# A change to a kernel

A Trainium2 kernel in raw Bass. Each change is traced through the code before it is run; then its result is given, and at the end why.

## The inputs

From the reference program:

~~~python
kernel_name = 'mk_seq_postln_d1_jaxref_r4_00c25b'
~~~

The reference program's inputs, by name, type and shape:

~~~text
L0_attn_hidden_states: float32 [8, 1024, 256]
L0_attn_Wq: float32 [256, 256]
L0_attn_bq: float32 [256]
L0_attn_Wk: float32 [256, 256]
L0_attn_bk: float32 [256]
L0_attn_Wv: float32 [256, 256]
L0_attn_bv: float32 [256]
L0_attn_Wo: float32 [256, 256]
L0_attn_bo: float32 [256]
L0_attn_gru_const: float32 [1, 16, 1, 1]
L0_attn_gru_W: float32 [8, 16]
L0_attn_gru_b: float32 [8]
L0_attn_rel_embed: float32 [80, 16]
L0_ffn_Wr: float32 [8, 256]
L0_ffn_W1: float32 [8, 256, 1024]
L0_ffn_b1: float32 [8, 1024]
L0_ffn_W2: float32 [8, 1024, 256]
L0_ffn_b2: float32 [8, 256]
L0_ffn_fw1: float32 [256, 1024]
L0_ffn_fb1: float32 [1024]
L0_ffn_fw2: float32 [1024, 256]
L0_ffn_fb2: float32 [256]
~~~

## The kernel

This version passes the check below. Parts that the changes do not touch are left out, as marked.

~~~python
import math
from contextlib import ExitStack
import numpy as np
import concourse.bass as bass
from concourse import mybir
P = 128
F32 = mybir.dt.float32
BF16 = mybir.dt.bfloat16
I32 = mybir.dt.int32
U32 = mybir.dt.uint32
ALU = mybir.AluOpType
ACT = mybir.ActivationFunctionType
AX = mybir.AxisListType
B, N, E = 8, 1024, 256
H, D = 16, 16
T = B * N
EC = E // P
HQ = 4
NI = N // P
NB, MAXD = 80, 200
NEG, POS = NB // 2 - 1, NB - 1
EPS = 1e-5
NE, TOPK, HID = 8, 2, 1024
CAP = max(int(1.25 * (T * TOPK / NE)), 4)
TT = T // P
RT = 256
SLOTS = NE * CAP
SPARE = SLOTS + T
ROWS = SPARE + RT
HC = HID // P
XW = E + 4
NETS = NE + 1
NTILE = (T * TOPK + NETS * (RT - 1)) // RT
FILL = 7
PIECES_Q = (0, 0, 1, 0, 2, 1)
PIECES_K = (0, 1, 0, 2, 0, 1)
def buckets(rel):
# ... lines 38 to 42 left out
    return (rel > 0) * nb + np.where(a < nb // 2, a, big)
REACH = int(max(r for r in range(N) if buckets(np.array(-r)) != NEG)) + 1
BAND = 2 * REACH + P - 2
LINE = BAND + P - 1
LO = REACH - 1
assert LO < 2 * P and BAND - LO < 3 * P
def shape_constants():
    v = (np.arange(LINE) - LO - (P - 1))[::-1]
    c = {"c_onehot": (np.arange(NB)[:, None] == buckets(v)[None, :]).astype(np.float32)}
    hd, hj = np.arange(P) // D, np.arange(P) // NI
    c["c_mask_hj"] = np.stack([(hd[:, None] + 8 * k == hj[None, :]) for k in range(EC)]).astype(np.float32)
    c["c_mask_h"] = np.stack([(hd[:, None] + 8 * k == np.arange(H)[None, :]) for k in range(EC)]).astype(np.float32)
    j, i = (np.arange(P) % NI)[:, None], np.arange(NI)[None, :]
    c["c_far"] = np.stack([j - i <= -2, j - i >= 2]).astype(np.float32)
    ind = np.zeros((32, N), np.float32)
# ... lines 58 to 63 stand in the diff
    c["c_token"] = (np.arange(TT)[None, :] * P + np.arange(P)[:, None]).astype(np.float32)
    c["c_tile"] = np.broadcast_to(np.arange(NTILE, dtype=np.float32), (P, NTILE))
    c["c_level"] = np.broadcast_to(np.arange(T // RT, dtype=np.float32) * RT, (P, T // RT))
    c["c_first"] = np.broadcast_to(np.arange(NETS, dtype=np.float32) * CAP, (P, NETS))
    c["c_step"] = np.broadcast_to(np.array([CAP] * NE + [T], np.float32), (P, NETS))
    fill = np.zeros((P, 2, XW), np.float32)
    fill[:, :, XW - 1] = T + np.arange(2)[None, :] * P + np.arange(P)[:, None]
    c["c_fill"] = fill.reshape(P, 2 * XW)
    c["c_before"] = (np.arange(P)[:, None] < np.arange(P)[None, :]).astype(np.float32)
    return c
def layer(nc, a, out):
    es = ExitStack()
    def dram(name, shape, dt):
        return nc.dram_tensor(name, shape, dt, kind="Internal").ap()
    line_d = dram("line_d", [H, LINE], F32)
    slab_d = dram("slab_d", [P, H, BAND], F32)
    q_d = dram("q_d", [3, B, E, N], BF16)
    k_d = dram("k_d", [3, B, E, N], BF16)
# ... lines 82 to 87 stand in the diff
    with es:
        def sem(name):
            return es.enter_context(nc.semaphore(name))
        def keep(name, shape, dt=F32):
            return es.enter_context(nc.sbuf_tensor(name, shape, dt))
        ident = keep("ident", [P, P])
# ... lines 94 to 100 stand in the diff
        merge(nc, a, ot_d, xg_d, acc_d, filled, ident, net_f, net_i, row_i)
        ffn(nc, a, xg_d, acc_d, ident, net_f, net_i, row_i)
        combine(nc, a, acc_d, out)
def project(nc, a, line_d, slab_d, fill, ident, q_d, k_d, far_d, v_d, gate_d):
    HT = N // 2
    NU = 4
    NS = NU + 1
    STORES = NS + 1
    with ExitStack() as es:
        def sb(name, shape, dt=F32):
            return es.enter_context(nc.sbuf_tensor(name, shape, dt))
        def sem(name):
            return es.enter_context(nc.semaphore(name))
# ... lines 114 to 116 left out
        falling = sb("falling", [P, H, BAND])
        slab = sb("slab", [P, H, BAND])
        ends = sb("ends", [P, 2, H])
        far_ends = sb("far_ends", [P, 2])
        far_mask = sb("far_mask", [P, 2, NI])
        far_t = sb("far_t", [P, NI])
        far_c = sb("far_c", [P, NI])
# ... lines 124 to 144 left out
        vt = sb("vt", [P, 2, 4, H, 2 * D])
# ... lines 146 to 149 left out
        pu = es.enter_context(nc.psum_tensor("pu", [P, 4, 512], F32))
        pv = es.enter_context(nc.psum_tensor("pv", [P, 2, 2, E], F32))
        pg = es.enter_context(nc.psum_tensor("pg", [P, 4, 2, H], F32))
# ... lines 153 to 174 left out
        def _(sp):
# ... lines 176 to 182 left out
            def store(b, s):
                t0 = s * HT
                sp.wait_ge(low_done, (2 * b + s + 1) * NS)
                for u in range(NU):
                    rows = slice((u % 2) * P, (u % 2 + 1) * P)
                    sp.dma_start((q_d, k_d)[u // 2][:, bass.ds(b, 1), rows, t0:t0 + HT].rearrange("s o p n -> p (s o) n"), parts[:, s, u]).then_inc(stored[s], 16)
                sp.dma_start(far_d[:, bass.ds(b, 1), :, t0:t0 + HT].rearrange("s o p n -> p (s o) n"), parts[:, s, NU]).then_inc(stored[s], 16)
                sp.wait_ge(v_read, (2 * b + s + 1) * 4)
                sp.dma_start(v_d[bass.ds(b * N + t0, HT), :].rearrange("(k p) n -> p k n", p=P),
                             vt[:, s].rearrange("p k h d -> p k (h d)")).then_inc(stored[s], 16)
                sp.wait_ge(slab_ready, 2 * (2 * b + s + 1))
                sp.dma_start(slab_d[:, bass.ds(2 * b + s, 1), :], slab[:, bass.ds(2 * b + s, 1), :]).then_inc(slab_stored, 16)
                if s == 1:
                    sp.wait_ge(gtok_done, 2 * b + 2)
                    sp.dma_start(gate_d[bass.ds(b, 1)].rearrange("o p n -> p (o n)"), gtok[:].rearrange("p a i h -> p (a i h)")).then_inc(g_stored, 16)
# ... lines 198 to 219 left out
        def _(pool):
# ... lines 221 to 228 left out
        def _(pe):
# ... lines 230 to 235 left out
            with pe.Fori(0, B) as b:
                for s in range(2):
                    h = 2 * b + s
                    pe.wait_ge(x_loaded[s], 16 * (b + 1))
                    for u in range(NU + 2):
# ... lines 241 to 247 left out
                        for c in range(EC):
                            mm = pe.matmul(pu[:, u % 4, :], w[:, c, :], xt[:, s, c, :], start=c == 0, stop=c == EC - 1)
                        mm.then_inc(unit_done, 1)
                    pe.wait_ge(v_read, 4 * h)
                    for t in range(4):
                        for c in range(EC):
                            mm = pe.matmul(pv[:, t // 2, t % 2, :], xt[:, s, c, t * P:(t + 1) * P], w_v[:, c, :], start=c == 0, stop=c == EC - 1)
# ... lines 255 to 257 left out
                    for t in range(4):
                        for c in range(EC):
                            mm = pe.matmul(pg[:, t].rearrange("p g h -> p (g h)"), xt[:, s, c, t * P:(t + 1) * P],
# ... lines 261 to 263 left out
        def _(act):
            act.wait_ge(loaded, 16 * len(weights))
            act.wait_ge(gates_set, 1)
            with act.Fori(0, B) as b:
                for s in range(2):
# ... lines 269 to 273 left out
                    for u in range(NU):
                        act.wait_ge(qk_full, h * NU + u + 1)
                        act.activation(parts[:, s, u, 0, :], full[:, u, :], ACT.Copy).then_inc(high_done, 1)
# ... lines 277 to 280 left out
                    for g in range(2):
                        act.wait_ge(unit_done, h * (NU + 2) + NU + g + 1)
                        act.activation(sig[:, g, :], pu[:, g, :], ACT.Sigmoid, bias=gate_bs[:, g:g + 1]).then_inc(sig_done, 1)
                    act.wait_ge(gl_done[s], b + 1)
                    act.wait_ge(g_step, 2 * h)
                    for g in range(2):
                        act.activation(gsig[:, g], pg[:, :, g, :], ACT.Sigmoid, bias=gate_bs[:, g:g + 1]).then_inc(gl_read, 1)
                    act.wait_ge(far_full, h + 1)
                    act.activation(parts[:, s, NU, 0, :], full[:, NU, :], ACT.Copy).then_inc(high_done, 1)
                    middle(NU)
        @block.vector
        def _(dve):
# ... lines 293 to 296 left out
            dve.tensor_reduce(wsum[:], gw[:], AX.X, ALU.add).then_inc(summed, 1)
# ... lines 298 to 302 left out
            dve.tensor_scalar(far_t[:], far_mask[:, 0, :], far_ends[:, 0:1], None, ALU.mult).then_inc(far_part, 1)
            dve.wait_ge(far_part, 1)
            dve.scalar_tensor_tensor(out=far_c[:], in0=far_mask[:, 1, :], scalar=far_ends[:, 1:2], in1=far_t[:],
                                     op0=ALU.mult, op1=ALU.add).then_inc(gates_set, 1)
# ... lines 307 to 309 left out
            for b in range(B):
                for s in range(2):
                    h = 2 * b + s
                    def rest_of(u):
                        dve.wait_ge(high_done, h * NS + u + 1)
                        dve.tensor_tensor(rest[:, u, :], full[:, u, :], parts[:, s, u, 0, :], ALU.subtract).then_inc(rest_done, 1)
                    dve.wait_ge(low_done, h * NS)
                    for u in range(NU):
                        dve.wait_ge(unit_done, h * (NU + 2) + u + 1)
                        scale = 1.0 / math.sqrt(D) if u < 2 else 1.0
                        dve.tensor_scalar(full[:, u, :], pu[:, u, :], b_qk[:, u // 2, u % 2:u % 2 + 1], scale, ALU.add, ALU.mult).then_inc(qk_full, 1)
                        if u > 0:
                            rest_of(u - 1)
                    rest_of(NU - 1)
                    dve.wait_ge(stored[s], 16 * STORES * b)
                    for t in range(4):
                        dve.wait_ge(v_done, 2 * h + t // 2 + 1)
                        dve.tensor_tensor(vt[:, s, t, :, 0:D], pv[:, t // 2, t % 2, :].rearrange("p (h d) -> p h d", d=D),
                                          b_v[:].rearrange("p (h d) -> p h d", d=D), ALU.add).then_inc(v_read, 1)
                    dve.wait_ge(sig_done, 2 * h + 2)
                    dve.tensor_scalar(gmix[:], sig[:, 1, :], gc_hj[:, 0:1], -1.0, ALU.mult, ALU.add).then_inc(mix_step, 1)
                    dve.wait_ge(mix_step, 2 * h + 1)
                    dve.tensor_tensor(gout[:], sig[:, 0, :], gmix[:], ALU.mult).then_inc(mix_step, 1)
                    dve.wait_ge(mix_step, 2 * h + 2)
                    for i in range(4):
                        ins = dve.tensor_scalar(full[:, NU, i * P:(i + 1) * P], gout[:, i * P:(i + 1) * P], 2.0,
                                                far_c[:, 4 * s + i:4 * s + i + 1], ALU.add, ALU.mult)
                    ins.then_inc(far_full, 1)
                    dve.wait_ge(gl_read, 2 * h + 2)
                    dve.tensor_tensor(gt1[:], gsig[:, 1], gc_h[:].rearrange("p (o h) -> p o h", o=1).to_broadcast([P, 4, H]), ALU.mult).then_inc(g_step, 1)
                    dve.wait_ge(g_step, 2 * h + 1)
                    dve.scalar_tensor_tensor(out=gt2[:], in0=gt1[:], scalar=-1.0, in1=gsig[:, 0], op0=ALU.add, op1=ALU.mult).then_inc(g_step, 1)
# ... lines 342 to 344 left out
                    for i in range(4):
                        ins = dve.tensor_scalar(gtok[:, :, 4 * s + i, :], gt2[:, i, :].rearrange("p (a h) -> p a h", h=4), 2.0, None, ALU.add)
                    ins.then_inc(gtok_done, 1)
                    rest_of(NU)
                    dve.wait_ge(slab_loaded, 16 * H)
                    dve.tensor_copy(slab[:, h, :], falling[:, h, ::-1]).then_inc(slab_turned, 1)
                    dve.wait_ge(slab_turned, h + 1)
                    for n, (lo, hi) in enumerate(((0, LO - P), (LO + 2 * P, BAND))):
# ... lines 353 to 613 stand in the diff
    TC, NB = 4, 3
    NCH = TT // TC
    PT = max(PARTS)
    ENDS = [sum(PARTS[:q + 1]) for q in range(len(PARTS))]
    TOP = [t + 7 for t in ENDS]
    SLOTS_N = TOP[-1] + NETS + 2
    LAST = len(PARTS) - 1
    with ExitStack() as es:
        def sb(name, shape, dt=F32):
            return es.enter_context(nc.sbuf_tensor("m_" + name, shape, dt))
        def sem(name):
            return es.enter_context(nc.semaphore("m_" + name))
        w_o = sb("w_o", [P, HQ, E])
        w_r = sb("w_r", [P, EC, NE])
        otl = sb("otl", [P, NB, HQ, TC * P])
        xr = sb("xr", [P, NB, TC, E])
        x1s = sb("x1s", [P, TT, XW])
# ... lines 631 to 637 left out
        lz, pr, oh1, oh2, tmp, taken, sel = (sb("r_" + n, [P, PT, NE]) for n in ("lz", "pr", "oh1", "oh2", "tmp", "taken", "sel"))
# ... lines 639 to 646 left out
        at = sb("at", [P, NETS])
# ... lines 648 to 650 left out
        level = sb("level", [P, T // RT])
        region = sb("region", [P, NETS])
        more = sb("more", [P, NETS, T // RT])
# ... lines 654 to 659 left out
        before = sb("before", [P, P])
        all1 = sb("all1", [P, P])
        slot_s = sb("slot_s", [P, TT, TOPK], U32)
        py = es.enter_context(nc.psum_tensor("m_py", [P, 3, 512], F32))
        px = es.enter_context(nc.psum_tensor("m_px", [P, 2, 512], F32))
        pl = es.enter_context(nc.psum_tensor("m_pl", [P, 2, 512], F32))
        pp = es.enter_context(nc.psum_tensor("m_pp", [P, 512], F32))
        loaded, w_zero = sem("loaded"), sem("w_zero")
        in_ready = [sem(f"in_ready{k}") for k in range(NB)]
# ... lines 669 to 671 left out
        step, shifted, exped, elig_done, counted, top_done, slots_done = (
            sem(n) for n in ("step", "shifted", "exped", "elig_done", "counted", "top_done", "slots_done"))
# ... lines 674 to 679 left out
        LOADS = len(consts) + 5
# ... lines 681 to 685 left out
        def _(sp):
# ... lines 687 to 704 left out
        def _(pool):
# ... lines 706 to 720 left out
        def _(pe):
# ... lines 722 to 726 left out
            def project_out(n):
# ... lines 728 to 732 left out
                for g in range(HQ):
                    mm = pe.matmul(py[:, n % 3, 0:E], otl[:, c % NB, g, t * P:(t + 1) * P], w_o[:, g, :], start=g == 0, stop=g == HQ - 1)
                mm.then_inc(y_done, 1)
            def turn(n):
                pe.wait_ge(x1_done, n + 1)
                if n >= 2:
                    pe.wait_ge(turned_out, n - 1)
                for k in range(EC):
                    mm = pe.transpose(px[:, n % 2, k * P:(k + 1) * P], x1s[:, n, k * P:(k + 1) * P], ident[:])
                mm.then_inc(turned, 1)
            def score(n):
# ... lines 744 to 747 left out
                for k in range(EC):
                    mm = pe.matmul(pl[:, q % 2, (n - begin(q)) * NE:(n - begin(q) + 1) * NE], x1t[:, n % 2, k * P:(k + 1) * P], w_r[:, k, :],
# ... lines 750 to 919 left out
def ffn(nc, a, xg_d, acc_d, ident, net_f, net_i, row_i):
    NROW = 4
    NX = 4
    KB = RT // P
    with ExitStack() as es:
        def sb(name, shape, dt=F32):
            return es.enter_context(nc.sbuf_tensor("f_" + name, shape, dt))
        def sem(name):
            return es.enter_context(nc.semaphore("f_" + name))
# ... lines 929 to 936 left out
        part = sb("part", [P, KB])
        wgt = sb("wgt", [P, NROW, KB])
        ids = sb("ids", [P, NROW, KB], U32)
        px = es.enter_context(nc.psum_tensor("f_px", [P, EC, 512], F32))
        ph = es.enter_context(nc.psum_tensor("f_ph", [P, 4, 512], F32))
        py = es.enter_context(nc.psum_tensor("f_py", [P, KB, 512], F32))
# ... lines 943 to 973 left out
            def turn(t):
                n = t % NX
                pe.wait_ge(x_in[n], (t // NX + 1) * 16)
                if t >= 1:
                    pe.wait_ge(out0, t)
                    pe.wait_ge(out1, t)
                for c in range(EC):
                    for k in range(KB):
                        mm = pe.transpose(px[:, c, k * P:(k + 1) * P], xin[:, n, k, c * P:(c + 1) * P], ident[:])
                mm.then_inc(turned, 1)
# ... lines 984 to 1089 left out
        def sb(name, shape, dt=F32):
            return es.enter_context(nc.sbuf_tensor("c_" + name, shape, dt))
        def sem(name):
            return es.enter_context(nc.semaphore("c_" + name))
        NBUF, G = 4, 4
        NG = TT // G
# ... lines 1096 to 1121 left out
            def store(g):
                act.wait_ge(res_done, (g + 1) * G)
                act.dma_start(rows(out, g), res[:, g % NBUF]).then_inc(stored[g % NBUF], 16)
# ... lines 1125 to 1193 left out
~~~

## The check

Each version is built for the chip and then run in the instruction-level simulator with its race detector on. The run must end, and the outputs must be finite and agree with the reference within bounds. A version can fail by a data race, a semaphore race, a deadlock, NaN or inf, wrong values, a read of memory that it has not written, or a refusal by the build. The simulator fills memory that was never written with NaN and refuses most reads of bytes that still belong to an earlier tile.

## Change 1, to the kernel above

~~~diff
--- before.py
+++ after.py
@@ -58,6 +58,7 @@
     for s in range(3):
         for b in range(NI):
             ind[8 * s + b, b * P:(b + 1) * P] = 1
+    ind[24:27] = 1
     c["c_ind"] = ind
     c["c_ident"] = np.eye(P, dtype=np.float32)
     c["c_order"] = np.broadcast_to(np.arange(NE, dtype=np.float32) - NE, (P, NE))
@@ -82,6 +83,8 @@
     far_d = dram("far_d", [3, B, P, N], BF16)
     v_d = dram("v_d", [T, 2 * E], F32)
     gate_d = dram("gate_d", [B, P, P], F32)
+    neg_d = dram("neg_d", [2, 3, 16, P], BF16)
+    rc_d = dram("rc_d", [2, 4, N // 2], F32)
     ot_d = dram("ot_d", [HQ, B, P, N], F32)
     xg_d = dram("xg_d", [ROWS, XW], F32)
     acc_d = dram("acc_d", [T + RT, E], F32)
@@ -94,7 +97,7 @@
         fill = keep("fill", [P, 2 * XW])
         filled = sem("filled")
         project(nc, a, line_d, slab_d, fill, ident, q_d, k_d, far_d, v_d, gate_d)
-        attend(nc, a, q_d, k_d, far_d, v_d, gate_d, slab_d, ot_d, ident, xg_d, acc_d, fill, filled)
+        attend(nc, a, q_d, k_d, far_d, v_d, gate_d, slab_d, neg_d, rc_d, ot_d, ident, xg_d, acc_d, fill, filled)
         net_f = keep("net_f", [P, NTILE])
         net_i = keep("net_i", [P, NTILE], I32)
         row_i = keep("row_i", [P, NTILE], I32)
@@ -353,261 +356,375 @@
                         dve.tensor_scalar(slab[:, h, lo:hi], slab[:, h, lo:hi], ends[:, n, h:h + 1], None, ALU.subtract).then_inc(slab_ready, 1)
 SIDE = (NI - 1) * P - LO
 WIDE = SIDE + N + LO
+NU = HQ * B
+NR = 16
+NH = 2 * NU
+NX = NH * NR
+NEAR_A = (((0, 1), (0, 1), (0, 1, 2), (1, 2, 3)), ((4, 5, 6), (4, 5, 6), (4, 5), (5, 6)))
+NEAR_B = (((2,), (2, 3), (3, 4), (5, 4)), ((2, 3), (7, 3), (6, 7), (7,)))
+NEAR_AV = (((1, 0, 4), (2, 0, 2), (2, 2, 2), (0, 0, 3), (3, 1, 3), (4, 2, 2), (5, 3, 1)),
+           ((6, 0, 4), (5, 0, 2), (5, 2, 2), (7, 1, 3), (4, 0, 3), (3, 0, 2), (2, 0, 1)))
+FAR = ((((6, 0, 4),), ((7, 0, 4),), ((5, 0, 3), (3, 0, 1)), ((4, 0, 2), (0, 3, 1))),
+       (((1, 0, 4),), ((0, 0, 4),), ((2, 1, 3), (4, 3, 1)), ((3, 2, 2), (7, 0, 1))))
+NF = 4 * len(FAR[0])
+FAR_AV = (((0, 6, 0, 2, 0), (0, 6, 2, 2, 2), (1, 7, 0, 2, 0), (1, 7, 2, 2, 2), (2, 5, 0, 3, 0), (2, 3, 0, 1, 3), (3, 4, 0, 2, 0), (3, 0, 3, 1, 2)),
+          ((0, 1, 0, 2, 0), (0, 1, 2, 2, 2), (1, 0, 0, 2, 0), (1, 0, 2, 2, 2), (2, 2, 1, 3, 0), (2, 4, 3, 1, 3), (3, 3, 2, 2, 0), (3, 7, 0, 1, 2)))
+NEAR_N = len(NEAR_AV[0])
+AV_N = NEAR_N + len(FAR_AV[0])
+FAR_AT, AV_AT, RAW_AT, INV_AT, END_AT = 6, 10, 25, 29, 35
+assert REACH <= 2 * P and NF == NR and AV_N < NR
 def window(i):
     return SIDE - (i * P - LO)
-def attend(nc, a, q_d, k_d, far_d, v_d, gate_d, slab_d, ot_d, ident, xg_d, acc_d, fill, filled):
-    R = NI * 4
-    STEPS = 4
-    BODIES = B // STEPS
+def place(s, j, c):
+    if s == 0:
+        return 4 * j + c if j < 4 else 14 + c if j == 4 else 3
+    return 4 * (j - 4) + c if j >= 4 else 16 + c if j == 3 else 3
+def attend(nc, a, q_d, k_d, far_d, v_d, gate_d, slab_d, neg_d, rc_d, ot_d, ident, xg_d, acc_d, fill, filled):
+    NG, NFB = 2, 3
     with ExitStack() as es:
         def sb(name, shape, dt=F32):
             return es.enter_context(nc.sbuf_tensor(name, shape, dt))
         def sem(name):
-            return es.enter_context(nc.semaphore(name))
+            return es.enter_context(nc.semaphore("a_" + name))
         qs = [sb(f"qs{k}", [P, 4, N], BF16) for k in range(2)]
         ks = [sb(f"ks{k}", [P, 4, N], BF16) for k in range(2)]
         vs = [sb(f"vs{k}", [P, NI, P]) for k in range(2)]
         gs = [sb(f"gs{k}", [P, NI, 4]) for k in range(2)]
         slab = sb("slab_a", [P, 4, BAND])
-        ind = sb("ind", [P, N])
-        gbias = [sb(f"gbias{k}", [P, WIDE]) for k in range(4)]
-        probs = sb("probs", [P, 2, N])
-        pts = sb("pts", [P, 2, 4, NI, P])
-        negm = sb("negm", [P, 4])
-        sums = sb("sums", [P, 2, 4])
-        rsum = sb("rsum", [P, 2, 4])
-        rs = sb("rs", [P, 2, 4, 32])
-        rsb = sb("rsb", [P, P])
-        ot = sb("ot", [P, 2, N])
+        gbias = [sb(f"gbias{k}", [P, WIDE]) for k in range(NG)]
+        tot = [sb(f"tot{k}", [P, N]) for k in range(2)]
+        probs = [sb(f"probs{k}", [P, 5 * P]) for k in range(2)]
+        near_t = [sb(f"near_t{k}", [P, 4, 18, P]) for k in range(2)]
+        far_t = [sb(f"far_t{k}", [P, 4, 512]) for k in range(NFB)]
+        negm = [sb(f"negm{k}", [P, NR]) for k in range(2)]
+        nfull = sb("nfull", [NR, P])
+        nrest = sb("nrest", [NR, P])
+        nparts = sb("nparts", [NR, 3, P], BF16)
+        raw = sb("raw", [P, 512])
+        sums = sb("sums", [P, NR])
+        rsum = sb("rsum", [P, NR])
+        rcb = sb("rcb", [P, 512])
+        ot = [sb(f"ot{k}", [P, 512]) for k in range(2)]
         sc = es.enter_context(nc.psum_tensor("sc", [P, 2, N], F32))
-        pt = es.enter_context(nc.psum_tensor("pt", [P, 3, 4, P], F32))
-        pop = es.enter_context(nc.psum_tensor("pop", [P, 2, 256], F32))
-        po, pr = pop[:, 0, 0:P], pop[:, 1, 0:P]
-        zeros_set, gbias_done, waited, pool_waited = (sem(x) for x in ("zeros_set", "gbias_done", "waited", "pool_waited"))
-        ind_in, consts_set = sem("ind_in"), sem("consts_set")
-        in_ready = [sem("in_ready0"), sem("in_ready1")]
+        pa = es.enter_context(nc.psum_tensor("pa", [P, 4, P], F32))
+        pb = es.enter_context(nc.psum_tensor("pb", [P, 4, P], F32))
+        fb = es.enter_context(nc.psum_tensor("fb", [P, 512], F32))
+        po = es.enter_context(nc.psum_tensor("po", [P, 512], F32))
+        ind_in, consts_set, zeros_set = sem("ind_in"), sem("consts_set"), sem("zeros_set")
+        qk_in = [sem("qk_in0"), sem("qk_in1")]
+        v_in = [sem("v_in0"), sem("v_in1")]
         slab_in = sem("slab_in")
-        scores_done, max_done, exp_done = (sem(x) for x in ("scores_done", "max_done", "exp_done"))
-        tr_done = sem("tr_done")
-        copied_a, copied_v = sem("copied_a"), sem("copied_v")
-        av_done, recip_done, rs_done, rcopied = (sem(x) for x in ("av_done", "recip_done", "rs_done", "rcopied"))
-        ot_done = [sem("ot_done0"), sem("ot_done1")]
+        gbias_done, scores_done, max_done, near_done = (sem(n) for n in ("gbias_done", "scores_done", "max_done", "near_done"))
+        turned_a, turned_b, copied_a, copied_b = (sem(n) for n in ("turned_a", "turned_b", "copied_a", "copied_b"))
+        neg_turned, neg_read, neg_step, neg_split, neg_out, neg_in = (sem(n) for n in ("neg_turned", "neg_read", "neg_step", "neg_split", "neg_out", "neg_in"))
+        far_done, far_exp, weighed, raw_done = (sem(n) for n in ("far_done", "far_exp", "weighed", "raw_done"))
+        sums_in, recip_done, rc_out, rcb_in, ot_done = (sem(n) for n in ("sums_in", "recip_done", "rc_out", "rcb_in", "ot_done"))
         ot_stored = [sem("ot_stored0"), sem("ot_stored1")]
-        LOADS = 17
         block = es.enter_context(nc.Block())
-        def by_scalar(r, half):
-            return half == 0 or r % 4 == 0
-        def halves(r, half):
-            n = [by_scalar(x // 2, x % 2) for x in range(2 * r + half + 1)]
-            return sum(n), len(n) - sum(n)
-        def bank(k, r, half):
-            return ((k * R + r) * 2 + half) % 3
-        per_body = SPARE // RT // (HQ * BODIES)
-        assert per_body % FILL == 0 and per_body * HQ * BODIES * RT == SPARE
-        SA, SV = halves(R - 1, 1)
-        rows = [(k, r) for k in range(STEPS) for r in range(R)]
-        def uses(body, k):
-            return body * (STEPS // 2) + k // 2
-        def blocks_before(m, k, i):
-            return m * NI + (i - 1 if i > 0 or k > 0 else 0)
+        QK = 16 * 16
+        assert SPARE // RT // FILL == 16
+        def where(x):
+            return x // 32, x // NR, x % NR
+        def due(x, at):
+            return x // NR - 1 - at // NR if x % NR == at % NR and 0 <= x // NR - 1 - at // NR < NH else None
+        def block_of(x):
+            return x // 4 % NI, x % 4
         @block.sync
         def _(sp):
-            sp.dma_start(ind[96:128, :], a["c_ind"]).then_inc(ind_in, 16)
+            def load_qk(u):
+                g, b, k = u // B, u % B, u % 2
+                if u >= 2:
+                    sp.wait_ge(scores_done, (u - 1) * 32)
+                    sp.wait_ge(gbias_done, (u - 1) * 32)
+                    sp.wait_ge(far_done, (u - 1) * 2 * NF)
+                for s in range(6):
+                    sp.dma_start(ks[k][D * s:D * s + D], k_d[PIECES_K[s], b, g * 64:(g + 1) * 64, :].rearrange("(h d) n -> d h n", d=D)).then_inc(qk_in[k], 16)
+                    sp.dma_start(qs[k][D * s:D * s + D], q_d[PIECES_Q[s], b, g * 64:(g + 1) * 64, :].rearrange("(h d) n -> d h n", d=D)).then_inc(qk_in[k], 16)
+                for s in range(3):
+                    sp.dma_start(qs[k][96 + 8 * s:104 + 8 * s], far_d[s, b, g * 32:(g + 1) * 32, :].rearrange("(h j) n -> j h n", j=NI)).then_inc(qk_in[k], 16)
+                sp.dma_start(gs[k][:].rearrange("p i h -> p (i h)"), gate_d[b, :, g * 32:(g + 1) * 32]).then_inc(qk_in[k], 16)
+            def load_v(u):
+                g, b, k = u // B, u % B, u % 2
+                if u >= 2:
+                    sp.wait_ge(weighed, (u - 1) * 2 * AV_N)
+                sp.dma_start(vs[k][:], v_d[b * N:(b + 1) * N, g * P:(g + 1) * P].rearrange("(j p) n -> p j n", p=P)).then_inc(v_in[k], 16)
+            def load_slab(g):
+                if g >= 1:
+                    sp.wait_ge(gbias_done, g * B * 32)
+                sp.dma_start(slab[:], slab_d[:, g * 4:(g + 1) * 4, :]).then_inc(slab_in, 16)
+            def place_neg(h):
+                k, s = h // 2 % 2, h % 2
+                sp.wait_ge(neg_split, h + 1)
+                sp.dma_start(neg_d[h % 2].rearrange("c r n -> r c n"), nparts[:]).then_inc(neg_out, 16)
+                sp.wait_ge(neg_out, (h + 1) * 16)
+                sp.dma_start(qs[k][120:123, :, s * 512:(s + 1) * 512], neg_d[h % 2].rearrange("c (h i) n -> c h (i n)", h=4)).then_inc(neg_in, 16)
+            def sums_out(h):
+                sp.wait_ge(raw_done, h + 1)
+                for hh in range(4):
+                    sp.dma_start(sums[32 * hh:32 * hh + 32, :], raw[32 * hh + D:32 * hh + D + 1, :].rearrange("p (q r) -> p q r", r=NR)).then_inc(sums_in, 16)
+            def recips_out(h):
+                sp.wait_ge(recip_done, h + 1)
+                sp.dma_start(rc_d[h % 2].rearrange("h (q r) -> (h q) r", r=NR), rsum[:]).then_inc(rc_out, 16)
+            def recips_in(h):
+                sp.wait_ge(rc_out, (h + 1) * 16)
+                if h >= 1:
+                    sp.wait_ge(ot_done, h)
+                for hh in range(4):
+                    sp.dma_start(rcb[32 * hh:32 * hh + 32, :], rc_d[h % 2, hh:hh + 1, :].to_broadcast([32, 512])).then_inc(rcb_in, 16)
+            def store(h):
+                g, b, s = h // 2 // B, h // 2 % B, h % 2
+                sp.wait_ge(ot_done, h + 1)
+                sp.dma_start(ot_d[g, b, :, s * 512:(s + 1) * 512], ot[h % 2][:]).then_inc(ot_stored[h % 2], 16)
+            sp.dma_start(tot[0][96:128, :], a["c_ind"]).then_inc(ind_in, 16)
+            load_slab(0)
+            sp.wait_ge(consts_set, 8)
+            load_qk(0)
+            load_qk(1)
+            load_v(0)
+            load_v(1)
             sp.dma_start(xg_d[SPARE:ROWS, :].rearrange("(p k) e -> p (k e)", k=2), fill[:]).then_inc(filled, 16)
             sp.dma_start(acc_d[T:T + RT, :].rearrange("(p k) e -> p k e", k=2),
                          fill[:].rearrange("p (k e) -> p k e", k=2)[:, :, 0:E]).then_inc(filled, 16)
-            sp.wait_ge(consts_set, 10)
-            with sp.Fori(0, HQ) as g:
-                with sp.Fori(0, BODIES) as bb:
-                    body = sp.snap(g * BODIES + bb)
-                    for k in range(STEPS):
-                        b = bb * STEPS + k
-                        kk = k % 2
-                        if k == 1:
-                            sp.wait_ge(gbias_done, body * (STEPS * R))
-                            sp.dma_start(slab[:], slab_d[:, bass.ds(g * 4, 4), :]).then_inc(slab_in, 16)
-                        sp.wait_ge(ot_done[kk], uses(body, k) * NI)
-                        for s in range(6):
-                            sp.dma_start(ks[kk][D * s:D * s + D], k_d[PIECES_K[s], bass.ds(b, 1), bass.ds(g * 64, 64), :].rearrange("o (h d) n -> d (o h) n", d=D)).then_inc(in_ready[kk], 16)
-                            sp.dma_start(qs[kk][D * s:D * s + D], q_d[PIECES_Q[s], bass.ds(b, 1), bass.ds(g * 64, 64), :].rearrange("o (h d) n -> d (o h) n", d=D)).then_inc(in_ready[kk], 16)
-                        for s in range(3):
-                            sp.dma_start(qs[kk][96 + 8 * s:104 + 8 * s], far_d[s, bass.ds(b, 1), bass.ds(g * 32, 32), :].rearrange("o (h j) n -> j (o h) n", j=NI)).then_inc(in_ready[kk], 16)
-                        sp.dma_start(vs[kk][:], v_d[bass.ds(b * N, N), bass.ds(g * P, P)].rearrange("(j p) n -> p j n", p=P)).then_inc(in_ready[kk], 16)
-                        sp.dma_start(gs[kk][:].rearrange("p i h -> p (i h)"), gate_d[bass.ds(b, 1), :, bass.ds(g * 32, 32)].rearrange("o p n -> p (o n)")).then_inc(in_ready[kk], 16)
-                    for c in range(per_body // FILL):
-                        row = body * (per_body * RT) + c * (FILL * RT)
-                        sp.dma_start(xg_d[bass.ds(row, FILL * RT), :].rearrange("(n p k) e -> p n (k e)", p=P, k=2),
-                                     fill[:].rearrange("p (o e) -> p o e", o=1).to_broadcast([P, FILL, 2 * XW])).then_inc(filled, 16)
+            for x in range(NX + NR + END_AT + 2):
+                u, h, r = where(x)
+                if due(x, 2) is not None:
+                    place_neg(due(x, 2))
+                if due(x, END_AT + 1) is not None:
+                    store(due(x, END_AT + 1))
+                if x % 32 == 22 and 2 <= u + 1 < NU:
+                    load_qk(u + 1)
+                if x % 32 == 26 and 2 <= u + 1 < NU:
+                    load_v(u + 1)
+                if x % (B * 32) == B * 32 - 2 and x // (B * 32) + 1 < HQ:
+                    load_slab(x // (B * 32) + 1)
+                if due(x, RAW_AT + 1) is not None:
+                    sums_out(due(x, RAW_AT + 1))
+                if due(x, INV_AT + 1) is not None:
+                    recips_out(due(x, INV_AT + 1))
+                if due(x, INV_AT + 3) is not None:
+                    recips_in(due(x, INV_AT + 3))
+                if x % 64 == 40 and x < NX:
+                    row = x // 64 * (FILL * RT)
+                    sp.dma_start(xg_d[row:row + FILL * RT, :].rearrange("(n p k) e -> p n (k e)", p=P, k=2),
+                                 fill[:].rearrange("p (o e) -> p o e", o=1).to_broadcast([P, FILL, 2 * XW])).then_inc(filled, 16)
+            for k in range(2):
+                sp.wait_ge(ot_stored[k], 16 * NH // 2)
         @block.gpsimd
         def _(pool):
             for t in gbias:
                 pool.memset(t[:], 0.0).then_inc(zeros_set, 1)
-            pool.wait_ge(zeros_set, 4)
-            with pool.Fori(0, HQ) as g:
-                with pool.Fori(0, BODIES) as bb:
-                    body = pool.snap(g * BODIES + bb)
-                    for k in range(STEPS):
-                        pool.wait_ge(in_ready[k % 2], (uses(body, k) + 1) * (16 * LOADS))
-                        if k == 0:
-                            pool.wait_ge(slab_in, (body + 1) * 16)
-                        for r in range(R):
-                            m = body * STEPS + k
-                            pool.wait_ge(max_done, m * R + (r - 3 if k > 0 or r > 3 else 0))
-                            pool.sem_inc(pool_waited, 1)
-                            pool.tensor_scalar(gbias[r % 4][:, SIDE:SIDE + BAND], slab[:, r % 4, :], gs[k % 2][:, r // 4, r % 4:r % 4 + 1], 1.0,
-                                               ALU.mult, ALU.mult).then_inc(gbias_done, 1)
+            pool.wait_ge(zeros_set, NG)
+            def gated(x):
+                u, h, r = where(x)
+                i, hh = block_of(x)
+                if x % 32 == 0:
+                    pool.wait_ge(qk_in[u % 2], (u // 2 + 1) * QK)
+                if x % (B * 32) == 0:
+                    pool.wait_ge(slab_in, (u // B + 1) * 16)
+                if x >= NG:
+                    pool.wait_ge(max_done, x - NG + 1)
+                pool.tensor_scalar(gbias[x % NG][:, SIDE:SIDE + BAND], slab[:, hh, :], gs[u % 2][:, i, hh:hh + 1], 1.0,
+                                   ALU.mult, ALU.mult).then_inc(gbias_done, 1)
+            def split_neg(h):
+                pool.wait_ge(neg_read, h + 1)
+                if h >= 1:
+                    pool.wait_ge(neg_out, h * 16)
+                pool.tensor_copy(nparts[:, 0, :], nfull[:]).then_inc(neg_step, 1)
+                pool.wait_ge(neg_step, 3 * h + 1)
+                pool.tensor_tensor(nrest[:], nfull[:], nparts[:, 0, :], ALU.subtract).then_inc(neg_step, 1)
+                pool.wait_ge(neg_step, 3 * h + 2)
+                pool.tensor_copy(nparts[:, 1, :], nrest[:]).then_inc(neg_step, 1)
+                pool.wait_ge(neg_step, 3 * h + 3)
+                pool.tensor_tensor(nparts[:, 2, :], nrest[:], nparts[:, 1, :], ALU.subtract).then_inc(neg_split, 1)
+            for x in range(NX + NR):
+                if x < NX:
+                    gated(x)
+                if x >= NR and x % NR == NG:
+                    split_neg(x // NR - 1)
         @block.tensor
         def _(pe):
-            pe.wait_ge(consts_set, 10)
-            with pe.Fori(0, HQ) as g:
-                with pe.Fori(0, BODIES) as bb:
-                    body = pe.snap(g * BODIES + bb)
-                    def scores(k, r):
-                        i, hh = r // 4, r % 4
-                        if r == 0:
-                            pe.wait_ge(in_ready[k % 2], (uses(body, k) + 1) * (16 * LOADS))
-                        for c in range(2):
-                            mm = pe.matmul(sc[:, r % 2, c * 512:(c + 1) * 512], qs[k % 2][:, hh, i * P:(i + 1) * P],
-                                           ks[k % 2][:, hh, c * 512:(c + 1) * 512], start=True, stop=True)
-                        mm.then_inc(scores_done, 1)
-                    def turn(k, r):
-                        m = body * STEPS + k
-                        for half in range(2):
-                            q = (k * R + r) * 2 + half - 3
-                            if q >= 0:
-                                k0, h0 = q // (2 * R), q % (2 * R)
-                                na, nv = halves(h0 // 2, h0 % 2)
-                                if by_scalar(h0 // 2, h0 % 2):
-                                    pe.wait_ge(copied_a, (body * STEPS + k0) * SA + na)
-                                else:
-                                    pe.wait_ge(copied_v, (body * STEPS + k0) * SV + nv)
-                            for j in range(4):
-                                jj = 4 * half + j
-                                mm = pe.transpose(pt[:, bank(k, r, half), j, :], probs[:, r % 2, jj * P:(jj + 1) * P], ident[:])
-                            mm.then_inc(tr_done, 1)
-                    def weigh(k, i, part):
-                        m = body * STEPS + k
-                        if part == 0:
-                            na, nv = halves(4 * i + 3, 1)
-                            pe.wait_ge(copied_a, m * SA + na)
-                            pe.wait_ge(copied_v, m * SV + nv)
-                            if i > 0:
-                                pe.wait_ge(ot_done[k % 2], uses(body, k) * NI + i)
-                            else:
-                                pe.wait_ge(ot_done[(k + 1) % 2], uses(body, k + 1) * NI)
-                        for j in range(3 * part, min(3 * part + 3, NI)):
-                            for hh in range(4):
-                                mm = pe.matmul(po[32 * hh:32 * hh + 32], vs[k % 2][:, j, 32 * hh:32 * hh + 32], pts[:, i % 2, hh, j, :],
-                                               start=j == 0, stop=j == NI - 1, skip_group_check=True)
-                        if part == 2:
-                            pe.wait_ge(rs_done, m * NI + i + 1)
-                            pe.transpose(pr, rs[:, i % 2, :, :].rearrange("p h o -> p (h o)"), ident[:]).then_inc(av_done, 1)
-                    scores(*rows[0])
-                    scores(*rows[1])
-                    for x in range(len(rows) + 4):
-                        if x < len(rows):
-                            pe.wait_ge(exp_done, (body * STEPS + rows[x][0]) * R + rows[x][1] + 1)
-                            if x + 2 < len(rows):
-                                scores(*rows[x + 2])
-                            turn(*rows[x])
-                        if x >= 4:
-                            k, r = rows[x - 4]
-                            if r % 4 < 3:
-                                weigh(k, r // 4, r % 4)
+            pe.wait_ge(consts_set, 8)
+            def scores(x):
+                u, h, r = where(x)
+                i, hh = block_of(x)
+                if x % 32 == 0:
+                    pe.wait_ge(qk_in[u % 2], (u // 2 + 1) * QK)
+                if x >= 2:
+                    pe.wait_ge(max_done, x - 1)
+                for c in range(2):
+                    mm = pe.matmul(sc[:, x % 2, c * 512:(c + 1) * 512], qs[u % 2][0:120, hh, i * P:(i + 1) * P],
+                                   ks[u % 2][0:120, hh, c * 512:(c + 1) * 512], start=True, stop=True)
+                mm.then_inc(scores_done, 1)
+            def turn(x):
+                u, h, r = where(x)
+                i, hh = block_of(x)
+                lo = max(i - 2, 0)
+                pe.wait_ge(near_done, x + 1)
+                if x >= 1:
+                    pe.wait_ge(copied_a, x)
+                for c, j in enumerate(NEAR_A[h % 2][i % 4]):
+                    mm = pe.transpose(pa[:, c, :], probs[x % 2][:, (j - lo) * P:(j - lo + 1) * P], ident[:])
+                mm.then_inc(turned_a, 1)
+                if x >= 1:
+                    pe.wait_ge(copied_b, x)
+                if r == 1 and h >= 1:
+                    pe.wait_ge(neg_read, h)
+                if r == NR - 1:
+                    turn_neg(h)
+                for c, j in enumerate(NEAR_B[h % 2][i % 4]):
+                    mm = pe.transpose(pb[:, c, :], probs[x % 2][:, (j - lo) * P:(j - lo + 1) * P], ident[:])
+                mm.then_inc(turned_b, 1)
+            def turn_neg(h):
+                pe.wait_ge(max_done, (h + 1) * NR)
+                pe.transpose(pb[0:NR, 2, :], negm[h % 2][:], ident[:]).then_inc(neg_turned, 1)
+            def far(h, t):
+                s, f, hh, k = h % 2, t // 4, t % 4, h // 2 % 2
+                if t == 0:
+                    pe.wait_ge(neg_in, (h + 1) * 16)
+                if h * NF + t >= 1:
+                    pe.wait_ge(far_exp, h * NF + t)
+                c = 0
+                for j, q, n in FAR[s][f]:
+                    i = 4 * s + q
+                    mm = pe.matmul(fb[:, c:c + n * P], ks[k][0:123, hh, j * P:(j + 1) * P], qs[k][0:123, hh, i * P:(i + n) * P],
+                                   start=True, stop=True)
+                    c += n * P
+                mm.then_inc(far_done, 1)
+            def weigh(h, m):
+                s, k = h % 2, h // 2 % 2
+                if m == 0:
+                    pe.wait_ge(copied_a, (h + 1) * NR)
+                    pe.wait_ge(copied_b, (h + 1) * NR)
+                    pe.wait_ge(v_in[k], (h // 4 + 1) * 16)
+                    if h >= 1:
+                        pe.wait_ge(raw_done, h)
+                if m < NEAR_N:
+                    j, q, n = NEAR_AV[s][m]
+                    c = place(s, j, q)
+                else:
+                    f, j, q, n, c = FAR_AV[s][m - NEAR_N]
+                    pe.wait_ge(far_exp, h * NF + 4 * f + 4)
+                for hh in range(4):
+                    if m < NEAR_N:
+                        of = near_t[h % 2][:, hh, c:c + n, :].rearrange("p c n -> p (c n)")
+                    else:
+                        of = far_t[(4 * h + f) % NFB][:, hh, c * P:(c + n) * P]
+                    mm = pe.matmul(po[32 * hh:32 * hh + 32, q * P:(q + n) * P], vs[k][:, j, 32 * hh:32 * hh + 32], of,
+                                   start=m == 0, stop=m == AV_N - 1, skip_group_check=True)
+                mm.then_inc(weighed, 1)
+            scores(0)
+            scores(1)
+            for x in range(NX + NR + AV_AT + NR):
+                if x + 2 < NX:
+                    scores(x + 2)
+                if 1 <= x <= NX:
+                    turn(x - 1)
+                h, m = (x - NR - AV_AT) // NR, (x - NR - AV_AT) % NR
+                if 0 <= h < NH and m < AV_N:
+                    weigh(h, m)
+                h, t = (x - NR - FAR_AT) // NR, (x - NR - FAR_AT) % NR
+                if 0 <= h < NH:
+                    far(h, t)
         @block.vector
         def _(dve):
-            for k in range(2):
-                dve.memset(qs[k][96:128], 0.0).then_inc(consts_set, 1)
             dve.wait_ge(ind_in, 16)
             for k in range(2):
                 for hh in range(4):
-                    dve.tensor_copy(ks[k][96:128, hh, :], ind[96:128, :]).then_inc(consts_set, 1)
-            with dve.Fori(0, HQ) as g:
-                with dve.Fori(0, BODIES) as bb:
-                    body = dve.snap(g * BODIES + bb)
-                    def bias_and_max(k, r):
-                        m = body * STEPS + k
-                        dve.wait_ge(gbias_done, m * R + r + 1)
-                        dve.wait_ge(scores_done, m * R + r + 1)
-                        dve.sem_inc(waited, 1)
-                        w = window(r // 4)
-                        dve.tensor_tensor_reduce(sc[:, r % 2, :], sc[:, r % 2, :], gbias[r % 4][:, w:w + N], -1.0, 3.0e38,
-                                                 ALU.add, ALU.min, negm[:, r % 4:r % 4 + 1]).then_inc(max_done, 1)
-                    def copy_out(k, r):
-                        m = body * STEPS + k
-                        i, hh = r // 4, r % 4
-                        if not by_scalar(r, 1):
-                            dve.wait_ge(tr_done, (m * R + r + 1) * 2)
-                            if hh == 1:
-                                dve.wait_ge(av_done, blocks_before(m, k, i))
-                            dve.tensor_copy(pts[:, i % 2, hh, 4:8, :], pt[:, bank(k, r, 1)]).then_inc(copied_v, 1)
-                    def reciprocals(k, i):
-                        m = body * STEPS + k
-                        dve.wait_ge(exp_done, m * R + 4 * i + 4)
-                        dve.reciprocal(rsum[:, i % 2, :], sums[:, i % 2, :]).then_inc(recip_done, 1)
-                        dve.wait_ge(recip_done, m * NI + i + 1)
-                        dve.wait_ge(av_done, blocks_before(m, k, i))
-                        dve.tensor_copy(rs[:, i % 2], rsum[:, i % 2, :].rearrange("p (h o) -> p h o", o=1).to_broadcast([P, 4, 32])).then_inc(rs_done, 1)
-                    def finish(k, i):
-                        m = body * STEPS + k
-                        if i == 0:
-                            dve.wait_ge(ot_stored[k % 2], uses(body, k) * 16)
-                        dve.wait_ge(rcopied, m * NI + i + 1)
-                        dve.wait_ge(av_done, m * NI + i + 1)
-                        dve.tensor_tensor(ot[:, k % 2, i * P:(i + 1) * P], po, rsb[:], ALU.mult).then_inc(ot_done[k % 2], 1)
-                    for x in range(len(rows) + 6):
-                        if x < len(rows):
-                            bias_and_max(*rows[x])
-                        if x >= 6 and rows[x - 6][1] % 4 == 3:
-                            finish(rows[x - 6][0], rows[x - 6][1] // 4)
-                        if 2 <= x <= len(rows) + 1:
-                            k, r = rows[x - 2]
-                            copy_out(k, r)
-                            if r % 4 == 3:
-                                reciprocals(k, r // 4)
+                    dve.tensor_copy(ks[k][96:128, hh, :], tot[0][96:128, :]).then_inc(consts_set, 1)
+            def bias_and_max(x):
+                u, h, r = where(x)
+                i, hh = block_of(x)
+                c = hh * 4 + i % 4
+                dve.wait_ge(gbias_done, x + 1)
+                dve.wait_ge(scores_done, x + 1)
+                if x == 0:
+                    dve.wait_ge(consts_set, 8)
+                if x >= 2:
+                    dve.wait_ge(near_done, x - 1)
+                if r == 0 and h >= 2:
+                    dve.wait_ge(neg_turned, h - 1)
+                w = window(i)
+                dve.tensor_tensor_reduce(tot[x % 2][:], sc[:, x % 2, :], gbias[x % NG][:, w:w + N], -1.0, 3.0e38,
+                                         ALU.add, ALU.min, negm[h % 2][:, c:c + 1]).then_inc(max_done, 1)
+            def copy_b(x):
+                u, h, r = where(x)
+                i, hh = block_of(x)
+                s, q = h % 2, i % 4
+                dve.wait_ge(turned_b, x + 1)
+                if r == 0 and h >= 2:
+                    dve.wait_ge(weighed, (h - 2) * AV_N + NEAR_N)
+                at = [place(s, j, q) for j in NEAR_B[s][q]]
+                step = at[1] - at[0] if len(at) > 1 else 1
+                dve.tensor_copy(near_t[h % 2][:, hh, at[0]:at[-1] + 1:step, :], pb[:, 0:len(at), :]).then_inc(copied_b, 1)
+            def read_neg(h):
+                dve.wait_ge(neg_turned, h + 1)
+                if h >= 1:
+                    dve.wait_ge(neg_split, h)
+                dve.tensor_copy(nfull[:], pb[0:NR, 2, :]).then_inc(neg_read, 1)
+            def invert(h):
+                dve.wait_ge(sums_in, (h + 1) * 64)
+                if h >= 1:
+                    dve.wait_ge(rc_out, h * 16)
+                dve.reciprocal(rsum[:], sums[:]).then_inc(recip_done, 1)
+            def finish(h):
+                dve.wait_ge(rcb_in, (h + 1) * 64)
+                if h >= 2:
+                    dve.wait_ge(ot_stored[h % 2], h // 2 * 16)
+                dve.tensor_tensor(ot[h % 2][:], raw[:], rcb[:], ALU.mult).then_inc(ot_done, 1)
+            for x in range(NX + NR + END_AT + 1):
+                if x < NX:
+                    bias_and_max(x)
+                if 2 <= x < NX + 2:
+                    copy_b(x - 2)
+                if due(x, 1) is not None:
+                    read_neg(due(x, 1))
+                if due(x, INV_AT) is not None:
+                    invert(due(x, INV_AT))
+                if due(x, END_AT) is not None:
+                    finish(due(x, END_AT))
         @block.scalar
         def _(act):
-            with act.Fori(0, HQ) as g:
-                with act.Fori(0, BODIES) as bb:
-                    body = act.snap(g * BODIES + bb)
-                    def exponential(k, r):
-                        m = body * STEPS + k
-                        i, hh = r // 4, r % 4
-                        act.wait_ge(max_done, m * R + r + 1)
-                        if k > 0 or r >= 2:
-                            act.wait_ge(tr_done, (m * R + r - 1) * 2)
-                        if hh == 0:
-                            act.wait_ge(rs_done, blocks_before(m, k, i))
-                        act.activation(probs[:, r % 2, :], sc[:, r % 2, :], ACT.Exp, bias=negm[:, r % 4:r % 4 + 1], scale=-1.0,
-                                       accum_out=sums[:, i % 2, hh:hh + 1]).then_inc(exp_done, 1)
-                    def copy_out(k, r):
-                        m = body * STEPS + k
-                        i, hh = r // 4, r % 4
-                        for half in range(2):
-                            if by_scalar(r, half):
-                                act.wait_ge(tr_done, (m * R + r) * 2 + half + 1)
-                                if hh == 0 and half == 0:
-                                    act.wait_ge(av_done, blocks_before(m, k, i))
-                                act.activation(pts[:, i % 2, hh, 4 * half:4 * half + 4, :], pt[:, bank(k, r, half)], ACT.Copy).then_inc(copied_a, 1)
-                    def copy_sums(k, i):
-                        m = body * STEPS + k
-                        act.wait_ge(av_done, m * NI + i + 1)
-                        act.activation(rsb[:], pr, ACT.Copy).then_inc(rcopied, 1)
-                    def store(k):
-                        act.wait_ge(ot_done[k % 2], (uses(body, k) + 1) * NI)
-                        act.dma_start(ot_d[bass.ds(g, 1), bass.ds(bb * STEPS + k, 1)].rearrange("o w p n -> p (o w n)"), ot[:, k % 2, :]).then_inc(ot_stored[k % 2], 16)
-                    for x in range(len(rows) + 5):
-                        if x > R and x % R == 10:
-                            store(x // R - 1)
-                        if x < len(rows):
-                            exponential(*rows[x])
-                        if x >= 5 and rows[x - 5][1] % 4 == 3:
-                            copy_sums(rows[x - 5][0], rows[x - 5][1] // 4)
-                        if 1 <= x <= len(rows):
-                            copy_out(*rows[x - 1])
-                    store(STEPS - 1)
-            for k in range(2):
-                act.wait_ge(ot_stored[k], 16 * HQ * B // 2)
+            def exp_near(x):
+                u, h, r = where(x)
+                i, hh = block_of(x)
+                c = hh * 4 + i % 4
+                lo, hi = max(i - 2, 0) * P, (min(i + 2, NI - 1) + 1) * P
+                act.wait_ge(max_done, x + 1)
+                if x >= 2:
+                    act.wait_ge(turned_b, x - 1)
+                act.activation(probs[x % 2][:, 0:hi - lo], tot[x % 2][:, lo:hi], ACT.Exp, bias=negm[h % 2][:, c:c + 1], scale=-1.0).then_inc(near_done, 1)
+            def exp_far(h, t):
+                s, f, hh = h % 2, t // 4, t % 4
+                g = 4 * h + f - NFB
+                w = sum(n for _, _, n in FAR[s][f]) * P
+                if hh == 0 and g >= 0:
+                    act.wait_ge(weighed, g // 4 * AV_N + NEAR_N + 2 * (g % 4 + 1))
+                act.wait_ge(far_done, h * NF + t + 1)
+                act.activation(far_t[(4 * h + f) % NFB][:, hh, 0:w], fb[:, 0:w], ACT.Exp).then_inc(far_exp, 1)
+            def copy_a(x):
+                u, h, r = where(x)
+                i, hh = block_of(x)
+                s, q = h % 2, i % 4
+                act.wait_ge(turned_a, x + 1)
+                if r == 0 and h >= 2:
+                    act.wait_ge(weighed, (h - 2) * AV_N + NEAR_N)
+                c, n = place(s, NEAR_A[s][q][0], q), len(NEAR_A[s][q])
+                act.activation(near_t[h % 2][:, hh, c:c + 4 * n - 3:4, :], pa[:, 0:n, :], ACT.Copy).then_inc(copied_a, 1)
+            def copy_raw(h):
+                act.wait_ge(weighed, (h + 1) * AV_N)
+                if h >= 1:
+                    act.wait_ge(ot_done, h)
+                act.activation(raw[:], po[:], ACT.Copy).then_inc(raw_done, 1)
+            for x in range(NX + NR + RAW_AT + 1):
+                if x < NX:
+                    exp_near(x)
+                h, t = (x - 1 - NR - FAR_AT) // NR, (x - 1 - NR - FAR_AT) % NR
+                if 0 <= h < NH:
+                    exp_far(h, t)
+                if due(x, RAW_AT) is not None:
+                    copy_raw(due(x, RAW_AT))
+                if 1 <= x <= NX:
+                    copy_a(x - 1)
 PARTS = (20, 18, 15, 11)
 assert sum(PARTS) == TT and TT % 4 == 0
 def merge(nc, a, ot_d, xg_d, acc_d, filled, ident, net_f, net_i, row_i):
~~~

### Trace

1. Hunks in order.
- `ind[24:27] = 1`: rows 120..122 of `ks` become ones.
- New DRAM tensors `neg_d` [2,3,16,128] bf16 and `rc_d` [2,4,512] fp32, passed to `attend`.
- New tables NEAR_A/B, NEAR_AV, FAR, FAR_AV; NU=32, NH=64, NX=1024, AV_N=15; `due(x, at)` fires at x=(h+1)·16+at.
- New SBUF tiles `tot`, `probs`, `near_t`, `far_t`, `negm`, `nfull`, `nrest`, `nparts`, `raw`, `sums`, `rsum`, `rcb`, `ot`. PSUM `sc`, `pa`, `pb`, `fb`, `po`.
- All five engine programs are rewritten and unrolled; the memset of `qs[k][96:128]` is removed.

2. Space per partition, in KiB: qs+ks 32, vs 8, slab at most 10 (BAND ≤ 638), gbias 2×7.5=15, tot 8, probs 5, near_t 2×36=72, far_t 24, raw/rcb/ot 8, small tiles about 2.5, ident and fill 2.5. The total is about 187, against about 208 usable. PSUM: `sc` takes 4 banks; `pa`, `pb`, `fb`, `po` take 2048 B each. That makes 8 of 8.

3. Counts. `load_qk` issues 12+3+1=16 DMAs, so QK=256 matches. SPARE=20480+8192=28672, and 28672/256/7=16 fills; `x % 64 == 40` with x<1024 gives 16, plus the two fixed fills as before. `consts_set` now gets 8 increments and the waits ask for 8.

4. Does removing the memset leave `qs` rows unwritten? `scores` reads `[0:120]`, all written by `load_qk`. `far` reads `[0:123]` at columns (4s+q)·128 with q+n≤4, inside half s; `place_neg(h)` writes `qs[k][120:123, :, s*512:...]` and `pe.wait_ge(neg_in, (h + 1) * 16)` guards the read. `tot[0][96:128]` is overwritten only after `dve.wait_ge(consts_set, 8)`.

5. Coverage and slots. For s=0, i=0 has near j 0..2 and far 3..7; i=3 has near 1..5 and far 0, 6, 7. `place`: q=3 gives A slots 7, 11, 15 and B slots 3, 17; NEAR_AV (3,1,3) reads 13..15, (4,2,2) reads 16..17, (5,3,1) reads 3. For s=1, q=0 gives B slots 3, 16, q=1 gives 13, 17, and (7,1,3) reads 13..15. Every slot sampled is written before it is read. m=0 spans all 512 columns of `po` with `start`, so the later matmuls accumulate.

6. Is there a cycle? Offsets below are from (h+1)·16.
- `weigh(h,0)` at +10 needs `copy_raw(h-1)` at ACT +9.
- `copy_raw(h)` at +25 needs `finish(h-1)` at DVE +19.
- `weigh` m=13 at +23 needs `exp_far` t=15 at +22, after `far` at +21.
- `exp_far` t=12 at +19 needs weighed=15h+9, given by m=8 at +18.
- `load_qk(u+1)` at 32u+22 needs the last `far` at 32u+21.
- `load_slab` at 254 needs gated(255), which needs only bias(253).
Each wait points to an earlier step, so these chains end.

7. Buffer reuse. `sc` is guarded by `max_done, x - 1`, `tot` by `near_done, x - 1`, `probs` by `turned_b, x - 1`, `pa` by `copied_a, x`, `fb` by `far_exp`, `negm` by `neg_turned, h - 1`. `sums` and `raw` are rewritten only after `ot_done`, which follows rcb_in, rc_out, recip_done and sums_in. `nparts` is guarded by `neg_out, h * 16`. `neg_d[h%2]` is rewritten after `neg_turned` of a later half, which PE issues after its `neg_in` wait. The Pool steps wait on `neg_step` between dependent instructions.

8. Bank `pb` now has two uses: slots 0..1 for NEAR_B and `pb[0:NR, 2, :]` for the turned maxima. The first half boundary, h=0:
- PE loop x=16, `turn(15)`: `turn_neg(0)` writes `pb[0:16, 2, :]` (neg_turned=1), then the NEAR_B transposes (turned_b=16).
- DVE loop x=17: `bias_and_max(17)`, then `copy_b(15)` (copied_b=16), then `read_neg(0)`: `dve.tensor_copy(nfull[:], pb[0:NR, 2, :]).then_inc(neg_read, 1)`.
- PE loop x=17: `scores(19)` waits max_done≥18, then `turn(16)` waits near_done≥17, copied_a≥16, copied_b≥16 and runs `pe.transpose(pb[:, c, :], ...)` for NEAR_B[1][0]=(2,3), on all 128 partitions.

9. Is that write ordered after `read_neg(0)`? The guard is `if r == 1 and h >= 1: pe.wait_ge(neg_read, h)`. In `turn(16)`, `where(16)` gives h=1 and r=0, so the guard does not fire; it fires in `turn(17)`. The other waits: max_done=18 comes from bias(17) and copied_b=16 from `copy_b(15)`, both issued on DVE before `read_neg(0)`. near_done=17 follows max_done=17, and copied_a=16 follows turned_a=16. None lies after the read. The increment that releases PE comes from the instruction directly in front of `read_neg`, so both accesses become ready together.

10. The bytes differ: the read covers bytes 1024..1535 on partitions 0..15, the write bytes 0..1023 on partitions 0..127. Both lie in one 2 KiB bank and share quadrant 0. The Trainium skill, "PSUM — Partial Sum Buffer", states that a TensorE write and a VectorE read in the same bank and quadrant collide even on disjoint columns, and that guards go by bank and quadrant rather than by address. The unordered pair recurs at x=16(h+1) for h=0..62.

11. Remaining places. The denominators come from `raw[32*hh + D]`, which needs column D of each head in `vt` to hold ones; the lines that fill `vt[..., D:2D]` are left out. The first `invert` runs at x=45, well after step 9. The `sums` DMA pairs a [1,32,16] source with a [32,16] destination, 512 elements each, in the order that `rc_d` restores. No SP DMA casts: `nparts`, `neg_d` and `qs` are all bf16. GpSimd touches only SBUF. The near exponent is −tot+negm = score − max; the far exponent adds −max through three bf16 pieces against the ones rows.

12. Weighing. The printed lines show no refusal, cycle or unwritten read. The one fault they do show is the missing order between `read_neg(0)` and the `pb` transposes of `turn(16)`. It is missing on every schedule and is met at the first half boundary, ahead of any reciprocal or output. The forecast is a PSUM bank conflict on `pb`, reported as a data race. A pass remains possible only if disjoint bytes in one bank go unreported.

Verdict before the run: it fails with a data race (chance of passing: 17 in 100).

### Result

The version failed with a data race.

~~~text
PsumBankConflict: PSUM bank conflict (core 0): PE WRITE(pb) and the earlier DVE READ(pb) both use PSUM bank 5, partitions 0-31, and nothing orders them: the earlier instruction is DVE instruction #519 and engine PE is only synchronized with DVE instructions through #518.
Prior Instruction I-24037 : DVE TensorCopy wait:S[a_neg_turned]>=1 out=[dt.float32@nfull_set:[[128, 16], [1, 128]]] in=[dt.float32@pb_set+256:[[512, 16], [1, 128]]]  update:S[a_neg_read]++1
Current Instruction I-6158 :  PE Matmult wait:S[a_copied_b]>=16 out=[dt.float32@pb_set:[[512, 128], [1, 128]]] in=[dt.float32@ident_set:[[128, 128], [1, 128]], dt.float32@probs0_set:[[640, 128], [1, 128]]] start_tensor_calc=True stop_tensor_calc=True is_transpose=True tile_size=(128, 128) tile_position=(0, 0) 
~~~

## Trying a fix

Steps 8 to 10 found it. DVE instruction #519 is `read_neg(0)`, reading `pb+256`; #518, the newest DVE instruction that PE knows, is `copy_b(15)`, matching PE's `a_copied_b>=16`. `turn(16)` has r=0, so the neg_read guard must move from r=1.

~~~diff
--- before.py
+++ after.py
@@ -568,5 +568,5 @@
                 if x >= 1:
                     pe.wait_ge(copied_b, x)
-                if r == 1 and h >= 1:
+                if r == 0 and h >= 1:
                     pe.wait_ge(neg_read, h)
                 if r == NR - 1:
~~~

`turn(16h)` now waits for `read_neg(h-1)` before touching `pb`, and later turns follow in PE order. No cycle appears: `read_neg(h-1)`, at DVE step 16h+1, needs `turn_neg(h-1)` from the previous PE step and an earlier split. Counts and space stay as they were. The other printed PSUM banks have guards before their first write. The main remaining risk is a fault this one hid, likely in the denominators, whose column of ones rests on left-out lines. Chance of passing: 77 in 100.

The patched version passed the check.

The run confirms that moving the guard to `r == 0` removes the reported conflict and that no second fault shows; the patched version was not run on a chip. It cures the fault: `neg_read` rises when the copy completes. In the forecast, "guards before their first write" is false as worded: `scores` waits on `max_done` only `if x >= 2`, which is enough, since `scores(0)` and `scores(1)` follow no read of `sc`. The remark on the denominators guessed at left-out lines.

## Why change 1 failed

The rule comes from the message and from the Trainium skill, "PSUM — Partial Sum Buffer": two engines must be ordered per bank and quadrant, whatever the columns.

Before the change, `po` and `pr` shared the bank of `pop`. `finish` waited for `rcopied` before it raised `ot_done`, so `weigh`'s wait on `ot_done` covered both reads.

On a chip an overlap is likely. That page reports status 1004 and wrong data for the colliding reader, here the maxima for the far blocks (not run).

The trace in hindsight. Steps 8 to 10 decided it. One phrase of step 6 is false: "Each wait points to an earlier step"; `load_slab` at step 254 waits for `gated(255)`, and the chain ends only because that needs bias(253). The doubt of step 12 is settled: disjoint bytes in one bank are reported. Step 11 rested on left-out lines for the ones in `vt`; the patched version passes, which closes that in the simulator.

To carry over. When a change puts a second use into a spare slot of a PSUM bank, find for each access the next access by another engine to any slot of that bank in a quadrant that both touch, and evaluate the condition of the guard between them (`r == ...`) at that exact index, including loop lags such as `turn(x - 1)`.
